# A change to a kernel

A Trainium2 kernel in raw Bass. Each change is traced through the code before it is run; then its result is given, and at the end why.

## The inputs

From the reference program:

~~~python
kernel_name = 'mk_dlrm_tower_d1_rec_r8_b34b01'
~~~

The reference program's inputs, by name, type and shape:

~~~text
r_dense_t: float32 [2048, 256]
ids: int32 [2048, 26]
tbl_0: float32 [1000, 64]
tbl_1: float32 [1000, 64]
tbl_2: float32 [1000, 64]
tbl_3: float32 [125000, 64]
tbl_4: float32 [12500, 64]
tbl_5: float32 [12500, 64]
tbl_6: float32 [12500, 64]
tbl_7: float32 [1000, 64]
tbl_8: float32 [12500, 64]
tbl_9: float32 [12500, 64]
tbl_10: float32 [1000, 64]
tbl_11: float32 [125000, 64]
tbl_12: float32 [125000, 64]
tbl_13: float32 [12500, 64]
tbl_14: float32 [12500, 64]
tbl_15: float32 [1000, 64]
tbl_16: float32 [1250, 64]
tbl_17: float32 [12500, 64]
tbl_18: float32 [1000, 64]
tbl_19: float32 [1000, 64]
tbl_20: float32 [1250, 64]
tbl_21: float32 [1000, 64]
tbl_22: float32 [1000, 64]
tbl_23: float32 [1250, 64]
tbl_24: float32 [1000, 64]
tbl_25: float32 [1250, 64]
W_top1: float32 [768, 512]
b_top1: float32 [512]
W_top2: float32 [512, 256]
b_top2: float32 [256]
W_top3: float32 [256, 1]
L0_rec_Wd: float32 [128, 256]
L0_rec_gd: float32 [128]
L0_rec_bd: float32 [128]
L0_rec_Ws: float32 [128, 64]
L0_rec_gs: float32 [128]
L0_rec_bs: float32 [128]
L0_rec_Wsi: float32 [32, 26]
L0_rec_gsi: float32 [32]
L0_rec_bsi: float32 [32]
L0_rec_Wl: float32 [512, 528]
L0_rec_gl: float32 [512]
L0_rec_bl: float32 [512]
~~~

## The kernel

This version passes the check below. Parts that the changes do not touch are left out, as marked.

~~~python
from contextlib import ExitStack
import numpy as np
import concourse.bass as bass
from concourse import mybir
F32 = mybir.dt.float32
F32R = mybir.dt.float32r
I32 = mybir.dt.int32
ALU = mybir.AluOpType
ACT = mybir.ActivationFunctionType
AX = mybir.AxisListType.X
EPS = 1e-5
VOCAB = [1000, 1000, 1000, 125000, 12500, 12500, 12500, 1000, 12500, 12500, 1000, 125000, 125000,
# ... lines 13 to 15 left out
D = 64
E = 128
NP = 32
DD = 256
ML = 512
USED = 384
H1, H2 = 512, 256
SQ = 4
GU = 8
SU = SQ * GU
UB = 4
SB = UB * SU
GB = UB * GU
NB = B // SB
NT = 13
PAIRS = (4, 3, 3, 3)
FIRST = (0, 4, 7, 10)
# ... lines 33 to 35 left out
SPAN = 6
UH = SU // 2
SLOTS = NP + 2
KC = 5
NK = 18
ZROW = NP * SLOTS
PACK = 384
# ... lines 43 to 50 left out
    at = [pair_at(p, k + 1) for k in range(NK) for p in range(NP)]
    taken, rows = set(), []
    for pair in at:
        if pair is None or pair in taken:
# ... lines 55 to 63 left out
def samples_of(t):
    return 128 * t // NF, (128 * t + 127) // NF
def parts_of_u(j):
    lo, hi = UH * j, UH * j + UH - 1
    parts = []
    for t in range(NT):
        first, last = samples_of(t)
        if first <= hi and last >= lo:
            parts.append((t, max(first, lo), min(last, hi)))
    assert parts[-1][0] < FIRST[j] + PAIRS[j]
    return parts
def dlrm_kernel(nc, a):
    scratch = nc.dram_tensor("products", (NB, UB, GU, 128, SLOTS), F32, kind="Internal").ap()
    with ExitStack() as ctx:
        def sb(name, shape, dt=F32):
            return ctx.enter_context(nc.sbuf_tensor(name, shape, dt))
        def pb(name):
            return ctx.enter_context(nc.psum_tensor(name, [128, 512], F32))
        def sem(name):
            return ctx.enter_context(nc.semaphore(name))
        eye = sb("eye", [128, 128])
# ... lines 85 to 93 left out
        bias_w = sb("bias_w", [128, E], F32R)
        bias_c = sb("bias_c", [128, SQ, SQ * NP], F32R)
# ... lines 96 to 99 left out
        wy_high = sb("wy_high", [128, E], F32R)
        wy_low = sb("wy_low", [128, E], F32R)
        gram = sb("gram", [128, 128])
# ... lines 103 to 106 left out
        wsi_c = sb("wsi_c", [128, NT * SPAN, NP])
# ... lines 108 to 115 left out
        b1z = sb("b1z", [128, 4])
        w2 = sb("w2", [128, 4, H2])
        b2 = sb("b2", [128, 2])
        w3 = sb("w3", [128, 2])
# ... lines 120 to 129 left out
        rows = sb("rows", [128, UB, GU, D])
        et = sb("et", [128, GU // 2, 128])
        prod = sb("prod", [128, GU, D])
        var_e = sb("var_e", [128, GU])
        var_g = sb("var_g", [128, GU])
        sd_e = sb("sd_e", [128, GU])
        rs_e = sb("rs_e", [128, GU])
        rows_n = sb("rows_n", [128, NT, 2, D])
        ut_high = sb("ut_high", [128, UH * NP], F32R)
        ut_low = sb("ut_low", [128, UH * NP], F32R)
        y_sq = sb("y_sq", [E, SU, NP])
        y_sum = sb("y_sum", [E, SU])
        y_sd = sb("y_sd", [E, SU])
        y_rs = sb("y_rs", [E, SU])
        feat = sb("feat", [E, UB, SU, SLOTS])
        zs = sb("zs", [128, 2, GU, SLOTS])
# ... lines 146 to 154 left out
        x_full = sb("x_full", [128, E])
        zb = sb("zb", [128, ZPAD])
        zc = sb("zc", [128, KC * 128])
        zt_high = sb("zt_high", [128, KC, 128], F32R)
        zt_low = sb("zt_low", [128, KC, 128], F32R)
        l_stat = sb("l_stat", [128, 6])
        l_mv = sb("l_mv", [128, 2])
        l_sd = sb("l_sd", [128, 1])
        l_rs = sb("l_rs", [128, 1])
        z_hat = sb("z_hat", [128, USED])
        hz = sb("hz", [128, 3, 128])
        h1 = sb("h1", [128, 4, 128])
        h2 = sb("h2", [128, 2, 128])
        y_row = sb("y_row", [1, NB, SB])
        eps_col = sb("eps_col", [128, 1])
        p_t, p_q, p_u, p_z, p_a, p_b = (pb(n) for n in ("p_t", "p_q", "p_u", "p_z", "p_a", "p_b"))
        p_y = ctx.enter_context(nc.psum_tensor("p_y", [128, 1024], F32))
        skew = zb[:, 3:3 + NP * (SLOTS + 1)].rearrange("b (p k) -> b p k", k=SLOTS + 1)
        plain = zb[:, 0:ZROW].rearrange("b (p c) -> b p c", c=SLOTS)
        diagonals = skew.rearrange("b p k -> b k p")
        slot_first = plain.rearrange("b p c -> b c p")
# ... lines 176 to 204 left out
        gathered = [sem(f"gathered{j}") for j in range(UB)]
        index_ready = sem("index_ready")
        et_put = sem("et_put")
        et_ready = sem("et_ready")
        q_done = sem("q_done")
        q_used = sem("q_used")
        var_summed = sem("var_summed")
        var_ready = sem("var_ready")
        sd_ready = sem("sd_ready")
        rs_ready = sem("rs_ready")
        rows_ready = sem("rows_ready")
        u_done = sem("u_done")
        ut_high_ready = sem("ut_high_ready")
        ut_low_ready = sem("ut_low_ready")
        y_done = sem("y_done")
        sq_ready = sem("sq_ready")
        y_summed = sem("y_summed")
        y_sd_ready = sem("y_sd_ready")
        y_rs_ready = sem("y_rs_ready")
        y_ready = sem("y_ready")
        z_done = sem("z_done")
        zs_ready = sem("zs_ready")
        z_stored = [sem(f"z_stored{m}") for m in range(2)]
        dense_x_in = sem("dense_x_in")
        dt_put = sem("dt_put")
        dt_ready = sem("dt_ready")
# ... lines 231 to 236 left out
        xt_ready = sem("xt_ready")
        zb_in = [sem(f"zb_in{quarter}") for quarter in range(UB)]
        read_begun = sem("read_begun")
        sum_put = sem("sum_put")
        zc_ready = sem("zc_ready")
        zt_done = sem("zt_done")
        zt_ready = sem("zt_ready")
        zt_low_ready = sem("zt_low_ready")
        pack_done = sem("pack_done")
        pack_ready = sem("pack_ready")
        l_done = sem("l_done")
        l_stat_ready = sem("l_stat_ready")
        l_var_ready = sem("l_var_ready")
        l_sd_ready = sem("l_sd_ready")
        l_rs_ready = sem("l_rs_ready")
        z_hat_ready = sem("z_hat_ready")
        hz_done = sem("hz_done")
        hz_ready = sem("hz_ready")
        h1_done = sem("h1_done")
        h1_half_done = sem("h1_half_done")
        h1_ready = sem("h1_ready")
        h2_done = sem("h2_done")
        h2_ready = sem("h2_ready")
# ... lines 260 to 279 stand in the diff
        FOLD = ((0, 1, 2), (3, 4))
        assert [c for chunks in FOLD for c in chunks] == list(range(KC))
        N_FIRST, N_X, N_TOP = 5, 3, 5
        block = ctx.enter_context(nc.Block())
        @block.sync
        def _(sp):
# ... lines 286 to 293 left out
            sp.dma_start(span_mask[:], a["span_mask"]).then_inc(wsi_in, 16)
            sp.dma_start(ids[:, 2:], a["ids"][:, 2:]).then_inc(ids_in, 16)
            dense = a["dense"].rearrange("(n b) d -> n b d", b=SB)
            def load_dense(i):
                sp.dma_start(dense_x[:], dense[i]).then_inc(dense_x_in, 16)
            def read_quarter(of, quarter):
# ... lines 300 to 308 stand in the diff
                        sp.wait_ge(dt_put, i + 1)
                        load_dense(i + 1)
                    if present(n, j)[2]:
                        of, quarter = (i - 1 if j < 2 else i), (j - 2) % UB
                        sp.wait_ge(zs_ready, UB * i + j - 1)
                        sp.dma_start(scratch[of, quarter].rearrange("g r c -> r g c"),
                                     zs[:, j % 2]).then_inc(z_stored[j % 2], 16)
                        if j < 2:
                            sp.wait_ge(z_stored[j % 2], 32 * i)
                            read_quarter(of, quarter)
                        if j == 3:
                            if layer:
                                sp.wait_ge(zc_ready, 2 * i)
                                sp.sem_inc(read_begun, 1)
                            for m in range(2):
                                sp.wait_ge(z_stored[m], 32 * i + 16)
                                read_quarter(of, m)
# ... lines 326 to 334 left out
            sp.wait_ge(et_put, 2)
            sp.dma_start(wl[:], a["Wl_rows"].rearrange("(c p) m -> p c m", p=128)).then_inc(wl_in, 16)
            def load_top():
                sp.dma_start(b1[:], a["b1"]).then_inc(top_weights_in, 16)
                sp.dma_start(w1[:, 3:5, :], a["W1"][ML:ML + DD, :].rearrange("(c p) m -> p c m", p=128)
                             ).then_inc(top_weights_in, 16)
# ... lines 341 to 347 stand in the diff
            sp.wait_ge(out_stored, 16)
        @block.gpsimd
        def _(pool):
            for n in range(NB):
                for j in range(UB):
                    k = UB * n + j
# ... lines 354 to 365 left out
        def _(pe):
            def hidden_1(n, m, chunks, out, start=True, stop=True):
                for c in chunks:
                    last = nc.tensor.matmul(out, w1[:, c, 128 * m:128 * m + 128],
                                            hz[:, c, :] if c < 3 else dt_all[:, n - 2, c - 3, :],
                                            start=start and c == chunks[0], stop=stop and c == chunks[-1])
                return last
            def turn_z_hat(i):
                pe.wait_ge(z_hat_ready, i - 1)
                for c in range(3):
                    last = nc.tensor.transpose(p_b[:, 128 * c:128 * c + 128], z_hat[:, 128 * c:128 * c + 128], eye[:])
                last.then_inc(hz_done, 1)
            def layer_matmuls(i, n):
                pe.wait_ge(zt_ready, i)
                pe.wait_ge(zt_low_ready, 2 * i - 1)
                if n == 1:
                    pe.wait_ge(top_ready, 1)
                for c in range(KC):
                    nc.tensor.matmul(p_b[:], zt_high[:, c, :], wk_low[:, c, :], start=c == 0, stop=False)
                for c in range(KC):
                    nc.tensor.matmul(p_b[:], zt_high[:, c, :], wk_high[:, c, :], start=False, stop=False)
                pe.wait_ge(zt_low_ready, 2 * i)
                for c in range(KC):
                    last = nc.tensor.matmul(p_b[:], zt_low[:, c, :], wk_high[:, c, :], start=False, stop=c == KC - 1)
                last.then_inc(l_done, 1)
# ... lines 391 to 394 left out
            nc.tensor.transpose(p_t[:, 0:E], wc_gs[:].rearrange("e h d -> e (h d)"), eye[:])
            nc.tensor.matmul(p_q[0:D, 0:D], wc[:], wc[:], start=True, stop=True)
            nc.tensor.matmul(p_q[D:2 * D, 0:D], wc[:], wc[:], start=True, stop=True).then_inc(wy_done, 1)
            pe.wait_ge(bs_picked, 1)
            nc.tensor.matmul(p_b[:, E:2 * E], bs_pick[:], eye[:], start=True, stop=True)
            pe.wait_ge(wsi_ready, 1)
# ... lines 401 to 409 stand in the diff
                        pe.wait_ge(gathered[j], 32 * PAIRS[j] * (i + 1))
                        after(pe, et_ready, k)
                        for m in range(PAIRS[j]):
                            last = nc.tensor.transpose(
                                p_t[:, 128 * m:128 * m + 128],
                                rows[:, j, 2 * m:2 * m + 2, :].rearrange("r g d -> r (g d)"), eye[:])
# ... lines 416 to 423 left out
                    if lag1:
# ... lines 425 to 428 left out
                        of = (j - 1) % UB
                        parts = parts_of_u(of)
# ... lines 431 to 437 left out
                        last.then_inc(u_done, 1)
                    if now:
                        pe.wait_ge(et_ready, k + 1)
                        after(pe, q_used, k)
                        for m in range(PAIRS[j]):
# ... lines 443 to 454 stand in the diff
                                                    start=c == 0, stop=c == 1)
                        last.then_inc(out_done, 1)
                    if lag1:
                        after(pe, y_ready, k - 1)
# ... lines 459 to 472 left out
                    if j == 3 and layer:
                        if n == 1:
                            pe.wait_ge(wk_summed, 1)
                        pe.wait_ge(zc_ready, 2 * i)
                        if units:
                            pe.wait_ge(xt_ready, i + 1)
# ... lines 479 to 486 stand in the diff
                        pe.wait_ge(x_weights_in, 16 * N_X)
                        for c in range(2):
                            last = nc.tensor.matmul(p_a[:, 0:E], dt[:, c, :], wd[:, c, :], start=c == 0, stop=c == 1)
                        last.then_inc(x_done, 1)
                    if lag2:
                        pe.wait_ge(y_ready, k - 1)
# ... lines 493 to 507 left out
                    if n == 0 and j >= 2:
                        if j == 2:
                            pe.wait_ge(bl_ready, 1)
                            pe.wait_ge(wl_in, 16)
                            pe.wait_ge(fold_ready, 1)
                        for c in FOLD[j - 2]:
# ... lines 514 to 529 stand in the diff
                                last = nc.tensor.matmul(p_b[:, 128 * m:128 * m + 128],
# ... lines 531 to 586 stand in the diff
                nc.scalar.activation(h1[:, m, :], of, ACT.Relu, bias=b1z[:, m:m + 1]).then_inc(h1_ready, 1)
            def relu_2(m, of):
                nc.scalar.activation(h2[:, m, :], of[:, 128 * m:128 * m + 128], ACT.Relu, bias=b2[:, m:m + 1]).then_inc(h2_ready, 1)
            def put_out(i, of):
                nc.scalar.copy(y_row[:, i - 2, :], of[0:1, 256:384]).then_inc(out_ready, 1)
# ... lines 592 to 600 stand in the diff
                        act.wait_ge(et_put, k + 1)
# ... lines 602 to 613 stand in the diff
                        act.wait_ge(u_done, k)
                        after(act, y_done, k - 1)
                        nc.scalar.copy(ut_high[:], p_u[:]).then_inc(ut_high_ready, 1)
                    if j == 3 and layer:
                        for quarter in range(UB):
                            act.wait_ge(zb_in[quarter], 16 * i)
                        act.wait_ge(sum_put, i)
                        after(act, pack_done, i - 1)
                        nc.scalar.copy(zc[:, 0:NK * NP].rearrange("b (k p) -> b k p", p=NP), diagonals[:, 0:NK, :]
# ... lines 623 to 639 stand in the diff
                        act.wait_ge(xt_done, i + 1)
# ... lines 641 to 652 stand in the diff
                        act.wait_ge(var_ready, k + 1)
                        m = 2 * PAIRS[j]
                        nc.scalar.activation(sd_e[:, 0:m], var_g[:, 0:m], ACT.Sqrt).then_inc(sd_ready, 1)
                    if j == 3 and layer:
                        act.wait_ge(zt_done, i)
# ... lines 658 to 670 left out
                    if j == 0 and units:
                        act.wait_ge(x_var_ready, i + 1)
                        nc.scalar.activation(x_sd[:], x_mv[:, 1:2], ACT.Sqrt, bias=eps_col[:]).then_inc(x_sd_ready, 1)
                    if n == 1 and j == 3:
                        act.wait_ge(top_ready, 1)
                    if (n, j) in ((0, 3), (1, 1)):
                        if n == 1:
                            act.wait_ge(wk_summed, 1)
# ... lines 679 to 711 stand in the diff
            nc.vector.tensor_tensor(index[:, 0, 0:PAIRS[0], :], ids[:, 1, 0:PAIRS[0], :], row_base[:, 0:PAIRS[0], :], ALU.add
                                    ).then_inc(index_ready, 1)
            nc.vector.tensor_tensor(index[:, 0, PAIRS[0]:, :], ids[:, 1, PAIRS[0]:, :], row_base[:, PAIRS[0]:, :], ALU.add
                                    ).then_inc(index_ready, 1)
            nc.vector.memset(eps_col[:], EPS).then_inc(prepared, 1)
            nc.vector.memset(gram[:], 0.0).then_inc(prepared, 1)
# ... lines 718 to 813 left out
            def normalize_layer(i):
                dve.wait_ge(l_done, i - 1)
                nc.vector.bn_stats(l_stat[:], p_b[:]).then_inc(l_stat_ready, 1)
                dve.wait_ge(top_weights_in, 16 * N_TOP)
                dve.wait_ge(l_stat_ready, i - 1)
                nc.vector.bn_aggr(l_mv[:], l_stat[:]).then_inc(l_var_ready, 1)
                dve.wait_ge(l_sd_ready, i - 1)
                nc.vector.reciprocal(l_rs[:], l_sd[:]).then_inc(l_rs_ready, 1)
# ... lines 822 to 833 stand in the diff
                        nc.vector.tensor_tensor(ut_low[:], p_u[:], ut_high[:].bitcast(F32), ALU.subtract).then_inc(ut_low_ready, 1)
                    if now:
                        dve.wait_ge(q_done, k + 1)
                        m = 2 * PAIRS[j]
                        nc.vector.tensor_tensor(prod[:, 0:m].rearrange("r g d -> r (g d)"), p_q[:, 0:D * m],
                                                rows[:, j, 0:m, :].rearrange("r g d -> r (g d)"), ALU.mult).then_inc(q_used, 1)
# ... lines 840 to 887 left out
                    if j == 3 and units:
                        after(dve, zc_ready, 2 * i)
                        nc.vector.tensor_reduce(skew[:, NP - 1:NP, 16], x_full[:], AX, ALU.add).then_inc(sum_put, 1)
                    if n == 0 and j == 1:
                        prepare_fold()
                    if n == 0 and 1 <= j < 3 or n == 1 and j == 0:
# ... lines 894 to 900 stand in the diff
    from concourse.bass_utils import run_bass_kernel_spmd as _run
    x = {k: np.asarray(v) for k, v in inputs.items()}
    pairs = interaction_rows()
    wl_cols = np.concatenate([x["L0_rec_Wl"].T, np.zeros((1, ML), np.float32)])
    first = np.array([r[1] for r in pairs]).reshape(KC, 128).T
# ... lines 906 to 908 left out
    at = np.arange(NT * 128)
# ... lines 910 to 964 left out
~~~

## The check

Each version is built for the chip and then run in the instruction-level simulator with its race detector on. The run must end, and the outputs must be finite and agree with the reference within bounds. A version can fail by a data race, a semaphore race, a deadlock, NaN or inf, wrong values, a read of memory that it has not written, or a refusal by the build. The simulator fills memory that was never written with NaN and refuses most reads of bytes that still belong to an earlier tile.

## Change 1, to the kernel above

~~~diff
--- before.py
+++ after.py
@@ -260,20 +260,21 @@
         out_done = sem("out_done")
         out_ready = sem("out_ready")
         out_stored = sem("out_stored")
+        zc_shared = sem("zc_shared")
+        h1_shared = sem("h1_shared")
+        h2_shared = sem("h2_shared")
         def after(eng, semaphore, count):
             if not isinstance(count, int) or count > 0:
                 eng.wait_ge(semaphore, count)
         def stages(n):
             return n < NB, 1 <= n <= NB, 2 <= n
-        def iterations(eng, body, peel=False):
-            body(0, 0)
-            body(1, 1)
-            with eng.Fori(2, NB - 1 if peel else NB) as i:
-                body(i, 2)
-            if peel:
-                body(NB - 1, NB - 1)
-            body(NB, NB)
-            body(NB + 1, NB + 1)
+        def iterations(eng, body, ending):
+            body(0, 0, range(UB))
+            body(1, 1, range(UB))
+            with eng.Fori(2, NB - 1) as i:
+                body(i, 2, range(UB))
+            body(NB - 1, NB - 1, range(UB - 1))
+            ending()
         def present(n, j):
             units, layer, _ = stages(n)
             return units, (layer if j < 1 else units), (layer if j < 2 else units)
@@ -300,9 +301,9 @@
                 sp.sem_inc(read_begun, 1)
                 sp.dma_start(zb[SU * quarter:SU * quarter + SU, 0:ZROW],
                              scratch[of, quarter].rearrange("g (s p) c -> (g s) (p c)", s=SQ)).then_inc(zb_in[quarter], 16)
-            def body(i, n):
+            def body(i, n, js):
                 units, layer, top = stages(n)
-                for j in range(UB):
+                for j in js:
                     if n == 0 and j == 3:
                         load_top()
                     if j == 2 and n < NB - 1:
@@ -341,7 +342,24 @@
                 sp.dma_start(w2[:], a["W2"].rearrange("(c p) m -> p c m", p=128)).then_inc(top_weights_in, 16)
                 sp.dma_start(b2[:], a["b2"]).then_inc(top_weights_in, 16)
                 sp.dma_start(w3[:], a["W3"]).then_inc(top_weights_in, 16)
-            iterations(sp, body, peel=True)
+            def store(of, quarter):
+                sp.wait_ge(zs_ready, UB * of + quarter + 1)
+                sp.dma_start(scratch[of, quarter].rearrange("g r c -> r g c"),
+                             zs[:, quarter % 2]).then_inc(z_stored[quarter % 2], 16)
+            def ending():
+                of = NB - 1
+                store(of, 1)
+                sp.wait_ge(zc_ready, 2 * of)
+                sp.sem_inc(read_begun, 1)
+                for m in range(2):
+                    sp.wait_ge(z_stored[m], 32 * of + 16)
+                    read_quarter(of, m)
+                store(of, 2)
+                store(of, 3)
+                for m in range(2):
+                    sp.wait_ge(z_stored[m], 32 * of + 32)
+                    read_quarter(of, 2 + m)
+            iterations(sp, body, ending)
             sp.wait_ge(out_ready, NB)
             sp.dma_start(a["out"].rearrange("(a b) c -> a (b c)", a=1),
                          y_row[:].rearrange("p n b -> p (n b)")).then_inc(out_stored, 16)
@@ -401,9 +419,9 @@
             nc.tensor.matmul(p_u[:, 0:SQ * NP], row_pick[:], wsi_c[:, 0:SQ, :].rearrange("r s p -> r (s p)"),
                              start=True, stop=True).then_inc(c_picked, 1)
             pe.wait_ge(units_ready, 1)
-            def body(i, n):
+            def body(i, n, js):
                 units, layer, top = stages(n)
-                for j in range(UB):
+                for j in js:
                     k = UB * i + j
                     now, lag1, lag2 = present(n, j)
                     if now:
@@ -443,12 +461,12 @@
                             last = nc.tensor.matmul(p_q[:, 128 * m:128 * m + 128], et[:, m, :], gram[:],
                                                     start=True, stop=True)
                         last.then_inc(q_done, 1)
-                    if j == 0 and top and n < NB:
+                    if j == 0 and top:
                         turn_z_hat(i)
                     if j == 2 and units:
                         pe.wait_ge(x_ready, i + 1)
                         nc.tensor.transpose(p_a[:, 128:256], x_full[:], eye[:]).then_inc(xt_done, 1)
-                    if j == 3 and top and n < NB:
+                    if j == 3 and top:
                         pe.wait_ge(h2_ready, 2 * (i - 1))
                         for c in range(2):
                             last = nc.tensor.matmul(p_b[0:1, 256:384], w3[:, c:c + 1], h2[:, c, :],
@@ -479,8 +497,7 @@
                         for c in range(KC - 1):
                             last = nc.tensor.transpose(p_a[:, 128 * c:128 * c + 128], zc[:, 128 * c:128 * c + 128], eye[:])
                         last.then_inc(zt_done, 1)
-                        if n < NB:
-                            after(pe, out_ready, i - 1)
+                        after(pe, out_ready, i - 1)
                         nc.tensor.transpose(p_b[:, PACK:PACK + 128], zc[:, 512:640], eye[:]).then_inc(pack_done, 1)
                     if j == 0 and units:
                         pe.wait_ge(dt_ready, 2 * (i + 1))
@@ -514,16 +531,16 @@
                             last = nc.tensor.matmul(p_b[:], fold[:, c, :], wl[:, c, :], start=c == 0, stop=c == KC - 1)
                         if j == 3:
                             last.then_inc(fold_done, 1)
-                    if j == 0 and top and n < NB:
+                    if j == 0 and top:
                         pe.wait_ge(dt_ready, 2 * (i - 1))
                         pe.wait_ge(hz_ready, i - 1)
                         for m in range(2):
                             hidden_1(i, m, (0, 1, 2, 3, 4), p_b[:, 128 * m:128 * m + 128])
-                    if j == 1 and top and n < NB:
+                    if j == 1 and top:
                         for m in range(2, 4):
                             last = hidden_1(i, m, (0, 1, 2, 3, 4), p_b[:, 128 * m:128 * m + 128])
                         last.then_inc(h1_done, 1)
-                    if j == 2 and top and n < NB:
+                    if j == 2 and top:
                         pe.wait_ge(h1_ready, 4 * (i - 1))
                         for m in range(2):
                             for c in range(4):
@@ -531,56 +548,145 @@
                                                         w2[:, c, 128 * m:128 * m + 128], h1[:, c, :],
                                                         start=c == 0, stop=c == 3)
                         last.then_inc(h2_done, 1)
-                    if j == 0 and n == NB:
-                        layer_matmuls(NB - 1, NB - 1)
-                    if j == 1 and n == NB:
-                        turn_z_hat(NB)
-                        pe.wait_ge(dt_ready, 2 * NB)
-                        pe.wait_ge(hz_ready, NB - 1)
-                        for m in range(4):
-                            last = hidden_1(NB, m, (0, 1, 2, 3, 4), p_y[:, 128 * m:128 * m + 128])
-                        last.then_inc(h1_done, 1)
-                    if j == 2 and n == NB:
-                        pe.wait_ge(h1_ready, 4 * (NB - 1))
-                        for m in range(2):
-                            for c in range(4):
-                                last = nc.tensor.matmul(p_y[:, 512 + 128 * m:640 + 128 * m],
-                                                        w2[:, c, 128 * m:128 * m + 128], h1[:, c, :],
-                                                        start=c == 0, stop=c == 3)
-                        last.then_inc(h2_done, 1)
-                    if j == 3 and n == NB:
-                        pe.wait_ge(h2_ready, 2 * (NB - 1))
-                        for c in range(2):
-                            last = nc.tensor.matmul(p_u[0:1, 256:384], w3[:, c:c + 1], h2[:, c, :], start=c == 0, stop=c == 1)
-                        last.then_inc(out_done, 1)
-                    if j == 3 and layer and n != NB - 1:
+                    if j == 3 and layer:
                         layer_matmuls(i, n)
-                    if j == 0 and n == NB + 1:
-                        for m in range(4):
-                            hidden_1(NB + 1, m, (3, 4), p_y[:, 512 * (m // 2) + 128 * (m % 2):512 * (m // 2) + 128 * (m % 2) + 128],
-                                     start=m % 2 == 0, stop=False)
-                        turn_z_hat(NB + 1)
-                        pe.wait_ge(hz_ready, NB)
-                        for m in range(4):
-                            last = hidden_1(NB + 1, m, (0, 1, 2),
-                                            p_y[:, 512 * (m // 2) + 128 * (m % 2):512 * (m // 2) + 128 * (m % 2) + 128],
-                                            start=False, stop=m % 2 == 1)
-                            if m % 2 == 1:
-                                last.then_inc(h1_half_done, 1)
-                    if j == 2 and n == NB + 1:
-                        pe.wait_ge(h1_ready, 4 * NB)
-                        for m in range(2):
-                            for c in range(4):
-                                last = nc.tensor.matmul(p_q[:, 128 * m:128 * m + 128],
-                                                        w2[:, c, 128 * m:128 * m + 128], h1[:, c, :],
-                                                        start=c == 0, stop=c == 3)
-                        last.then_inc(h2_done, 1)
-                    if j == 3 and n == NB + 1:
-                        pe.wait_ge(h2_ready, 2 * NB)
-                        for c in range(2):
-                            last = nc.tensor.matmul(p_u[0:1, 256:384], w3[:, c:c + 1], h2[:, c, :], start=c == 0, stop=c == 1)
-                        last.then_inc(out_done, 1)
-            iterations(pe, body, peel=True)
+            def partial_sums(of, parts, first):
+                for at, (t, lo, hi) in enumerate(parts):
+                    w = SPAN * t - samples_of(t)[0]
+                    last = nc.tensor.matmul(
+                        p_u[:, NP * (lo - UH * of):NP * (hi + 1 - UH * of)],
+                        rows_n[:, t, :, :].rearrange("r h d -> r (h d)"),
+                        wsi_c[:, w + lo:w + hi + 1, :].rearrange("r s p -> r (s p)"),
+                        start=first and at == 0, stop=parts[at] == parts_of_u(of)[-1], skip_group_check=True)
+                return last
+            def bias_of_y(half_at):
+                for h in range(2):
+                    nc.tensor.matmul(half_at[h], bias_w[D * h:D * h + D, :],
+                                     bias_c[D * h:D * h + D].rearrange("r s c -> r (s c)"),
+                                     start=True, stop=False)
+            def high_of_y(half_at):
+                for w in (wy_low, wy_high):
+                    for h in range(2):
+                        nc.tensor.matmul(half_at[h], w[D * h:D * h + D, :],
+                                         ut_high[D * h:D * h + D, :], start=False, stop=False)
+            def low_of_y(half_at):
+                for h in range(2):
+                    last = nc.tensor.matmul(half_at[h], wy_high[D * h:D * h + D, :],
+                                            ut_low[D * h:D * h + D, :], start=False, stop=True)
+                last.then_inc(y_done, 1)
+            def products(unit, last_of_y):
+                pe.wait_ge(y_ready, last_of_y)
+                pe.wait_ge(zs_ready, unit)
+                for g in range(GU):
+                    for s in range(SQ):
+                        f = feat[:, unit % UB, GU * s + g, :]
+                        last = nc.tensor.matmul(p_z[32 * s:32 * s + 32, SLOTS * g:SLOTS * g + SLOTS],
+                                                f[:, 2:SLOTS], f, start=True, stop=True)
+                last.then_inc(z_done, 1)
+            def turn_products(c, out):
+                return nc.tensor.transpose(out, zc[:, 128 * c:128 * c + 128], eye[:])
+            def hidden_1_half(n, half, chunks, start, stop):
+                for m in (2 * half, 2 * half + 1):
+                    last = hidden_1(n, m, chunks, p_y[:, 512 * half + 128 * (m % 2):512 * half + 128 * (m % 2) + 128],
+                                    start=start and m % 2 == 0, stop=stop and m % 2 == 1)
+                return last
+            def hidden_2(m, c):
+                return nc.tensor.matmul(p_q[:, 128 * m:128 * m + 128], w2[:, c, 128 * m:128 * m + 128], h1[:, c, :],
+                                        start=c == 0, stop=c == 3)
+            def result(out):
+                for c in range(2):
+                    last = nc.tensor.matmul(out, w3[:, c:c + 1], h2[:, c, :], start=c == 0, stop=c == 1)
+                last.then_inc(out_done, 1)
+            def ending():
+                i, k = NB - 1, UB * NB - 1
+                in_p_y = (p_y[:, 0:512], p_y[:, 512:1024])
+                in_p_t_p_q = (p_t[:], p_q[:])
+                pe.wait_ge(gathered[3], 32 * PAIRS[3] * NB)
+                pe.wait_ge(et_ready, k)
+                for m in range(PAIRS[3]):
+                    last = nc.tensor.transpose(
+                        p_t[:, 128 * m:128 * m + 128],
+                        rows[:, 3, 2 * m:2 * m + 2, :].rearrange("r g d -> r (g d)"), eye[:])
+                last.then_inc(et_put, 1)
+                pe.wait_ge(rows_ready, k)
+                pe.wait_ge(ut_low_ready, k - 1)
+                partial_sums(2, parts_of_u(2)[:2], True)
+                pe.wait_ge(et_ready, k + 1)
+                pe.wait_ge(q_used, k)
+                for m in range(PAIRS[3]):
+                    last = nc.tensor.matmul(p_q[:, 128 * m:128 * m + 128], et[:, m, :], gram[:], start=True, stop=True)
+                last.then_inc(q_done, 1)
+                partial_sums(2, parts_of_u(2)[2:], False).then_inc(u_done, 1)
+                pe.wait_ge(y_ready, k - 1)
+                bias_of_y(in_p_y)
+                pe.wait_ge(zc_ready, 2 * i - 1)
+                pe.wait_ge(xt_ready, NB)
+                for c in range(KC - 1):
+                    last = turn_products(c, p_a[:, 128 * c:128 * c + 128])
+                last.then_inc(zt_done, 1)
+                pe.wait_ge(ut_high_ready, k)
+                high_of_y(in_p_y)
+                pe.wait_ge(ut_low_ready, k)
+                low_of_y(in_p_y)
+                products(k - 2, k - 1)
+                pe.wait_ge(h2_ready, 2 * (i - 1))
+                result(p_b[0:1, 256:384])
+                pe.wait_ge(rows_ready, k + 1)
+                partial_sums(3, parts_of_u(3), True).then_inc(u_done, 1)
+                pe.wait_ge(q_used, k + 1)
+                bias_of_y(in_p_t_p_q)
+                pe.wait_ge(zc_ready, 2 * i)
+                pe.wait_ge(out_ready, i - 1)
+                turn_products(KC - 1, p_b[:, PACK:PACK + 128]).then_inc(pack_done, 1)
+                pe.wait_ge(ut_high_ready, k + 1)
+                high_of_y(in_p_t_p_q)
+                pe.wait_ge(ut_low_ready, k + 1)
+                low_of_y(in_p_t_p_q)
+                layer_matmuls(i, i)
+                products(k - 1, k)
+                hidden_1_half(NB, 0, (3, 4), True, False)
+                hidden_1_half(NB, 1, (3, 4), True, False)
+                products(k, k + 2)
+                turn_z_hat(NB)
+                pe.wait_ge(hz_ready, NB - 1)
+                for half in range(2):
+                    hidden_1_half(NB, half, (0, 1, 2), False, True).then_inc(h1_half_done, 1)
+                for c in range(4):
+                    pe.wait_ge(h1_ready, 4 * (NB - 2) + c + 1)
+                    hidden_2(0, c)
+                for c in range(4):
+                    last = hidden_2(1, c)
+                last.then_inc(h2_done, 1)
+                hidden_1_half(NB + 1, 0, (3, 4), True, False)
+                hidden_1_half(NB + 1, 1, (3, 4), True, False)
+                pe.wait_ge(h2_ready, 2 * (NB - 1))
+                result(p_u[0:1, 256:384])
+                for c in range(KC - 1):
+                    if c == 0:
+                        pe.wait_ge(zc_ready, 2 * i + 1)
+                    if c == 2:
+                        pe.wait_ge(zc_shared, 1)
+                    last = turn_products(c, p_a[:, 128 * c:128 * c + 128])
+                last.then_inc(zt_done, 1)
+                pe.wait_ge(zc_ready, 2 * i + 3)
+                turn_products(KC - 1, p_b[:, PACK:PACK + 128]).then_inc(pack_done, 1)
+                layer_matmuls(NB, NB)
+                turn_z_hat(NB + 1)
+                pe.wait_ge(hz_ready, NB)
+                for half in range(2):
+                    hidden_1_half(NB + 1, half, (0, 1, 2), False, True).then_inc(h1_half_done, 1)
+                for half in range(2):
+                    pe.wait_ge(h1_ready, 4 * (NB - 1) + half + 1)
+                    pe.wait_ge(h1_shared, half + 1)
+                    for m in range(2):
+                        for c in (2 * half, 2 * half + 1):
+                            last = nc.tensor.matmul(p_q[:, 128 * m:128 * m + 128], w2[:, c, 128 * m:128 * m + 128], h1[:, c, :],
+                                                    start=c == 0 and m == 0, stop=c == 3 and m == 1)
+                last.then_inc(h2_done, 1)
+                pe.wait_ge(h2_ready, 2 * (NB - 1) + 1)
+                pe.wait_ge(h2_shared, 1)
+                result(p_u[0:1, 256:384])
+            iterations(pe, body, ending)
         @block.scalar
         def _(act):
             def relu_1(m, of):
@@ -592,9 +698,9 @@
             act.wait_ge(units_ready, 1)
             nc.scalar.activation(x_sd[:], eps_col[:], ACT.Sqrt).then_inc(table_loaded, 1)
             act.wait_ge(table_loaded, 1)
-            def body(i, n):
+            def body(i, n, js):
                 units, layer, top = stages(n)
-                for j in range(UB):
+                for j in js:
                     k = UB * i + j
                     now, lag1, lag2 = present(n, j)
                     if now:
@@ -602,12 +708,12 @@
                         after(act, q_done, k)
                         nc.scalar.copy(et[:, 0:PAIRS[j], :].rearrange("d m r -> d (m r)"), p_t[:, 0:128 * PAIRS[j]]
                                        ).then_inc(et_ready, 1)
-                    if j == 3 and top and n < NB:
+                    if j == 3 and top:
                         act.wait_ge(h2_done, i - 1)
                         after(act, out_done, i - 2)
                         relu_2(0, p_b)
                         relu_2(1, p_b)
-                    if j == 0 and top and n < NB:
+                    if j == 0 and top:
                         act.wait_ge(l_var_ready, i - 1)
                         nc.scalar.activation(l_sd[:], l_mv[:, 1:2], ACT.Sqrt, bias=eps_col[:]).then_inc(l_sd_ready, 1)
                     if lag1:
@@ -623,17 +729,12 @@
                                        ).then_inc(zc_ready, 1)
                         nc.scalar.copy(zc[:, NK * NP:].rearrange("b (k p) -> b k p", p=NP), slot_first[:, 0:2, :]
                                        ).then_inc(zc_ready, 1)
-                    if j == 3 and n == NB:
-                        act.wait_ge(h2_done, NB - 1)
-                        after(act, out_done, NB - 2)
-                        relu_2(0, p_y[:, 512:])
-                        relu_2(1, p_y[:, 512:])
                     if j == 0 and units:
                         act.wait_ge(dt_put, i + 1)
                         after(act, x_done, i)
                         nc.scalar.copy(dt[:].rearrange("d c b -> d (c b)"), p_a[:, 0:DD]).then_inc(dt_ready, 1)
                         nc.scalar.copy(dt_all[:, i].rearrange("d c b -> d (c b)"), p_a[:, 0:DD]).then_inc(dt_ready, 1)
-                    if j == 0 and top and n < NB:
+                    if j == 0 and top:
                         act.wait_ge(hz_done, i - 1)
                         nc.scalar.copy(hz[:].rearrange("d c b -> d (c b)"), p_b[:, 0:USED]).then_inc(hz_ready, 1)
                     if j == 2 and units:
@@ -641,12 +742,12 @@
                         after(act, z_done, UB * i)
                         nc.scalar.copy(feat[:].rearrange("e u (s g) c -> e c u g s", s=SQ)[:, 0],
                                        p_a[:, 128:256].rearrange("e (u g s) -> e u g s", s=SQ, u=UB)).then_inc(xt_ready, 1)
-                    if j == 2 and top and n < NB:
+                    if j == 2 and top:
                         act.wait_ge(h1_done, i - 1)
                         after(act, h2_done, i - 2)
                         for m in range(4):
                             relu_1(m, p_b[:, 128 * m:128 * m + 128])
-                    if j == 3 and top and n < NB:
+                    if j == 3 and top:
                         act.wait_ge(out_done, i - 1)
                         put_out(i, p_b)
                     if now:
@@ -679,33 +780,85 @@
                         for c in range(KC - 1) if n == 0 else (KC - 1,):
                             act.wait_ge(wk_ready, c + 1)
                             nc.scalar.copy(wk_high[:, c, :], wk[:, c, :]).then_inc(wk_high_ready, 1)
-                    if j == 1 and n == NB or j == 0 and n == NB + 1:
-                        act.wait_ge(l_var_ready, i - 1)
-                        nc.scalar.activation(l_sd[:], l_mv[:, 1:2], ACT.Sqrt, bias=eps_col[:]).then_inc(l_sd_ready, 1)
-                        act.wait_ge(hz_done, i - 1)
-                        nc.scalar.copy(hz[:].rearrange("d c b -> d (c b)"), p_b[:, 0:USED]).then_inc(hz_ready, 1)
-                    if j == 2 and n == NB:
-                        act.wait_ge(h1_done, NB - 1)
-                        after(act, h2_done, NB - 2)
-                        for m in range(4):
-                            relu_1(m, p_y[:, 128 * m:128 * m + 128])
-                    if j == 3 and n == NB:
-                        act.wait_ge(out_done, NB - 1)
-                        put_out(NB, p_u)
-                    if j == 2 and n == NB + 1:
-                        act.wait_ge(h1_half_done, 1)
-                        relu_1(0, p_y[:, 0:128])
-                        relu_1(1, p_y[:, 128:256])
-                        act.wait_ge(h1_half_done, 2)
-                        relu_1(2, p_y[:, 512:640])
-                        relu_1(3, p_y[:, 640:768])
-                    if j == 3 and n == NB + 1:
-                        act.wait_ge(h2_done, NB)
-                        relu_2(0, p_q)
-                        relu_2(1, p_q)
-                        act.wait_ge(out_done, NB)
-                        put_out(NB + 1, p_u)
-            iterations(act, body)
+            def ending():
+                i, k = NB - 1, UB * NB - 1
+                act.wait_ge(et_put, k + 1)
+                act.wait_ge(q_done, k)
+                nc.scalar.copy(et[:, 0:PAIRS[3], :].rearrange("d m r -> d (m r)"), p_t[:, 0:128 * PAIRS[3]]
+                               ).then_inc(et_ready, 1)
+                for quarter in range(UB):
+                    act.wait_ge(zb_in[quarter], 16 * i)
+                act.wait_ge(sum_put, i)
+                act.wait_ge(pack_done, i - 1)
+                nc.scalar.copy(zc[:, 0:NK * NP].rearrange("b (k p) -> b k p", p=NP), diagonals[:, 0:NK, :]
+                               ).then_inc(zc_ready, 1)
+                act.wait_ge(u_done, k)
+                act.wait_ge(y_done, k - 1)
+                nc.scalar.copy(ut_high[:], p_u[:]).then_inc(ut_high_ready, 1)
+                act.wait_ge(var_ready, k + 1)
+                m = 2 * PAIRS[3]
+                nc.scalar.activation(sd_e[:, 0:m], var_g[:, 0:m], ACT.Sqrt).then_inc(sd_ready, 1)
+                act.wait_ge(h2_done, i - 1)
+                act.wait_ge(out_done, i - 2)
+                relu_2(0, p_b)
+                relu_2(1, p_b)
+                nc.scalar.copy(zc[:, NK * NP:].rearrange("b (k p) -> b k p", p=NP), slot_first[:, 0:2, :]
+                               ).then_inc(zc_ready, 1)
+                act.wait_ge(zt_done, i)
+                act.wait_ge(l_done, i - 1)
+                nc.scalar.copy(zt_high[:, 0:4, :].rearrange("r c b -> r (c b)"), p_a[:]).then_inc(zt_ready, 1)
+                act.wait_ge(y_done, k)
+                act.wait_ge(y_summed, k - 1)
+                nc.scalar.activation(y_sq[:].rearrange("e b p -> e (b p)"), p_y[:], ACT.Square).then_inc(sq_ready, 1)
+                act.wait_ge(out_done, i - 1)
+                put_out(i, p_b)
+                act.wait_ge(z_done, k - 1)
+                act.wait_ge(z_stored[1], 16 * 2 * i)
+                nc.scalar.copy(zs[:, 1].rearrange("r g c -> r (g c)"), p_z[:, 0:GU * SLOTS]).then_inc(zs_ready, 1)
+                act.wait_ge(u_done, k + 1)
+                nc.scalar.copy(ut_high[:], p_u[:]).then_inc(ut_high_ready, 1)
+                act.wait_ge(y_summed, k)
+                nc.scalar.activation(y_sd[:], y_sum[:], ACT.Sqrt, bias=eps_col[:], scale=1.0 / NP).then_inc(y_sd_ready, 1)
+                act.wait_ge(y_done, k + 1)
+                for h, at in ((0, p_t), (1, p_q)):
+                    nc.scalar.activation(y_sq[:, UH * h:UH * h + UH].rearrange("e b p -> e (b p)"), at[:], ACT.Square
+                                         ).then_inc(sq_ready, 1)
+                act.wait_ge(y_summed, k + 2)
+                nc.scalar.activation(y_sd[:], y_sum[:], ACT.Sqrt, bias=eps_col[:], scale=1.0 / NP).then_inc(y_sd_ready, 1)
+                act.wait_ge(z_done, k)
+                act.wait_ge(z_stored[0], 16 * (2 * NB - 1))
+                nc.scalar.copy(zs[:, 0].rearrange("r g c -> r (g c)"), p_z[:, 0:GU * SLOTS]).then_inc(zs_ready, 1)
+                act.wait_ge(z_done, k + 1)
+                act.wait_ge(z_stored[1], 16 * (2 * NB - 1))
+                nc.scalar.copy(zs[:, 1].rearrange("r g c -> r (g c)"), p_z[:, 0:GU * SLOTS]).then_inc(zs_ready, 1)
+                def norm_and_turn(n):
+                    act.wait_ge(l_var_ready, n)
+                    nc.scalar.activation(l_sd[:], l_mv[:, 1:2], ACT.Sqrt, bias=eps_col[:]).then_inc(l_sd_ready, 1)
+                    act.wait_ge(hz_done, n)
+                    nc.scalar.copy(hz[:].rearrange("d c b -> d (c b)"), p_b[:, 0:USED]).then_inc(hz_ready, 1)
+                norm_and_turn(NB - 1)
+                for quarter in range(UB):
+                    act.wait_ge(zb_in[quarter], 16 * NB)
+                act.wait_ge(sum_put, NB)
+                act.wait_ge(pack_done, i)
+                nc.scalar.copy(zc[:, 0:256].rearrange("b (k p) -> b k p", p=NP), diagonals[:, 0:8, :]).then_inc(zc_ready, 1)
+                nc.scalar.copy(zc[:, 512:NK * NP].rearrange("b (k p) -> b k p", p=NP), diagonals[:, 16:NK, :]).then_inc(zc_ready, 1)
+                nc.scalar.copy(zc[:, NK * NP:].rearrange("b (k p) -> b k p", p=NP), slot_first[:, 0:2, :]
+                               ).then_inc(zc_ready, 1)
+                act.wait_ge(out_done, NB - 1)
+                put_out(NB, p_u)
+                act.wait_ge(zt_done, NB)
+                act.wait_ge(l_done, NB - 1)
+                nc.scalar.copy(zt_high[:, 0:4, :].rearrange("r c b -> r (c b)"), p_a[:]).then_inc(zt_ready, 1)
+                norm_and_turn(NB)
+                for half in range(2):
+                    act.wait_ge(h1_half_done, 3 + half)
+                    relu_1(2 * half, p_y[:, 512 * half:512 * half + 128])
+                act.wait_ge(h2_done, NB)
+                relu_2(0, p_q)
+                act.wait_ge(out_done, NB)
+                put_out(NB + 1, p_u)
+            iterations(act, body, ending)
         @block.vector
         def _(dve):
             dve.wait_ge(ids_first_in, 16)
@@ -822,12 +975,12 @@
                 dve.wait_ge(l_rs_ready, i - 1)
                 nc.vector.tensor_scalar(z_hat[:], p_b[:, 0:USED], l_mv[:, 0:1], l_rs[:], ALU.subtract, ALU.mult
                                 ).then_inc(z_hat_ready, 1)
-            def body(i, n):
+            def body(i, n, js):
                 units, layer, top = stages(n)
-                for j in range(UB):
+                for j in js:
                     k = UB * i + j
                     now, lag1, _ = present(n, j)
-                    if j == 0 and top and n < NB or j == 1 and n == NB or j == 0 and n == NB + 1:
+                    if j == 0 and top:
                         normalize_layer(i)
                     if lag1:
                         dve.wait_ge(ut_high_ready, k)
@@ -894,7 +1047,89 @@
                         prepare_layers(j - 1 if n == 0 else 2)
                     if n == 1 and 1 <= j < 3:
                         prepare_layers(j + 2)
-            iterations(dve, body)
+            def lower_turned(n):
+                dve.wait_ge(pack_done, n)
+                dve.wait_ge(l_done, n - 1)
+                nc.vector.tensor_copy(zt_high[:, KC - 1, :], p_b[:, PACK:PACK + 128]).then_inc(pack_ready, 1)
+                dve.wait_ge(pack_ready, n)
+                nc.vector.tensor_tensor(zt_low[:, KC - 1, :], p_b[:, PACK:PACK + 128],
+                                        zt_high[:, KC - 1, :].bitcast(F32), ALU.subtract).then_inc(zt_low_ready, 1)
+                dve.wait_ge(zt_ready, n)
+                nc.vector.tensor_tensor(zt_low[:, 0:KC - 1, :].rearrange("r c b -> r (c b)"), p_a[:],
+                                        zt_high[:, 0:KC - 1, :].rearrange("r c b -> r (c b)").bitcast(F32),
+                                        ALU.subtract).then_inc(zt_low_ready, 1)
+            def relu_by_dve(out, of, bias):
+                return nc.vector.tensor_scalar(out, of, bias, 0.0, ALU.add, ALU.max)
+            def ending():
+                i, k = NB - 1, UB * NB - 1
+                m = 2 * PAIRS[3]
+                dve.wait_ge(q_done, k + 1)
+                nc.vector.tensor_tensor(prod[:, 0:m].rearrange("r g d -> r (g d)"), p_q[:, 0:D * m],
+                                        rows[:, 3, 0:m, :].rearrange("r g d -> r (g d)"), ALU.mult).then_inc(q_used, 1)
+                dve.wait_ge(q_used, k + 1)
+                nc.vector.tensor_reduce(var_e[:, 0:m], prod[:, 0:m], AX, ALU.add).then_inc(var_summed, 1)
+                dve.wait_ge(var_summed, k + 1)
+                nc.vector.tensor_scalar(var_g[:, 0:m], var_e[:, 0:m], 0.0, EPS, ALU.max, ALU.add).then_inc(var_ready, 1)
+                dve.wait_ge(ut_high_ready, k)
+                nc.vector.tensor_tensor(ut_low[:], p_u[:], ut_high[:].bitcast(F32), ALU.subtract).then_inc(ut_low_ready, 1)
+                dve.wait_ge(sd_ready, k + 1)
+                nc.vector.reciprocal(rs_e[:, 0:m], sd_e[:, 0:m]).then_inc(rs_ready, 1)
+                dve.wait_ge(rs_ready, k + 1)
+                dve.wait_ge(u_done, k)
+                nc.vector.tensor_tensor(
+                    rows_n[:, FIRST[3]:FIRST[3] + PAIRS[3]].rearrange("r t h d -> r (t h) d"), rows[:, 3, 0:m, :],
+                    rs_e[:, 0:m].unsqueeze(2).to_broadcast([128, m, D]), ALU.mult).then_inc(rows_ready, 1)
+                lower_turned(i)
+                dve.wait_ge(ut_high_ready, k + 1)
+                nc.vector.tensor_tensor(ut_low[:], p_u[:], ut_high[:].bitcast(F32), ALU.subtract).then_inc(ut_low_ready, 1)
+                dve.wait_ge(sq_ready, k)
+                nc.vector.tensor_reduce(y_sum[:], y_sq[:], AX, ALU.add).then_inc(y_summed, 1)
+                dve.wait_ge(y_sd_ready, k)
+                nc.vector.reciprocal(y_rs[:], y_sd[:]).then_inc(y_rs_ready, 1)
+                for h in range(2):
+                    dve.wait_ge(sq_ready, k + 1 + h)
+                    nc.vector.tensor_reduce(y_sum[:, UH * h:UH * h + UH],
+                                            y_sq[:, UH * h:UH * h + UH], AX, ALU.add).then_inc(y_summed, 1)
+                dve.wait_ge(y_rs_ready, k)
+                dve.wait_ge(z_done, k - UB)
+                nc.vector.tensor_tensor(feat[:, 2, :, 2:SLOTS], p_y[:].rearrange("e (b p) -> e b p", p=NP),
+                                        y_rs[:].unsqueeze(2).to_broadcast([E, SU, NP]), ALU.mult).then_inc(y_ready, 1)
+                dve.wait_ge(y_sd_ready, k + 1)
+                dve.wait_ge(y_ready, k)
+                nc.vector.reciprocal(y_rs[:], y_sd[:]).then_inc(y_rs_ready, 1)
+                dve.wait_ge(y_rs_ready, k + 1)
+                dve.wait_ge(z_done, k + 1 - UB)
+                for h, at in ((0, p_t), (1, p_q)):
+                    b = slice(UH * h, UH * h + UH)
+                    nc.vector.tensor_tensor(feat[:, 3, b, 2:SLOTS], at[:].rearrange("e (b p) -> e b p", p=NP),
+                                            y_rs[:, b].unsqueeze(2).to_broadcast([E, UH, NP]), ALU.mult).then_inc(y_ready, 1)
+                normalize_layer(NB)
+                dve.wait_ge(zc_ready, 2 * i)
+                nc.vector.tensor_reduce(skew[:, NP - 1:NP, 16], x_full[:], AX, ALU.add).then_inc(sum_put, 1)
+                dve.wait_ge(h2_done, NB - 2)
+                for half in range(2):
+                    dve.wait_ge(h1_half_done, 1 + half)
+                    for n in (2 * half, 2 * half + 1):
+                        at = 512 * half + 128 * (n % 2)
+                        relu_by_dve(h1[:, n, :], p_y[:, at:at + 128], b1z[:, n:n + 1]).then_inc(h1_ready, 1)
+                dve.wait_ge(out_done, NB - 2)
+                dve.wait_ge(h2_done, NB - 1)
+                for n in range(2):
+                    relu_by_dve(h2[:, n, :], p_q[:, 128 * n:128 * n + 128], b2[:, n:n + 1]).then_inc(h2_ready, 1)
+                for quarter in range(UB):
+                    dve.wait_ge(zb_in[quarter], 16 * NB)
+                dve.wait_ge(zt_done, i)
+                nc.vector.tensor_copy(zc[:, 256:512].rearrange("b (k p) -> b k p", p=NP), diagonals[:, 8:16, :]
+                                      ).then_inc(zc_shared, 1)
+                lower_turned(NB)
+                normalize_layer(NB + 1)
+                for half in range(2):
+                    dve.wait_ge(h1_half_done, 3 + half)
+                    at = 512 * half + 128
+                    relu_by_dve(h1[:, 2 * half + 1, :], p_y[:, at:at + 128], b1z[:, 2 * half + 1:2 * half + 2]).then_inc(h1_shared, 1)
+                dve.wait_ge(h2_done, NB)
+                relu_by_dve(h2[:, 1, :], p_q[:, 128:256], b2[:, 1:2]).then_inc(h2_shared, 1)
+            iterations(dve, body, ending)
 _TABLES = [f"tbl_{f}" for f in range(NF)]
 def kernel(**inputs):
     import concourse.bacc as _bacc
~~~

### Trace

1. Hunks in order.
 - Semaphores `zc_shared`, `h1_shared` and `h2_shared` are added. `iterations` becomes body 0, body 1, Fori 2..NB-2, body NB-1 with j = 0..2, then `ending()`.
 - SP: `store` and `ending` take over the last stores (`zs`, `z_stored`) and the last reads (`zb`, `zb_in`).
 - PE: the n = NB and NB+1 branches are removed. `ending` writes p_t, p_q, p_u, p_y, p_z, p_a and p_b.
 - ACT: the tail is rewritten, with `zc` filled in three pieces and h1 and h2 only in part.
 - DVE: the tail is rewritten, with `lower_turned`, `relu_by_dve`, a share of `zc`, of h1 and of h2.

2. SP counts, with i = NB-1 and k = 4NB-1. The body stops after j = 2, which stored quarter 0 of i, so `z_stored[0]` reaches 32i+16. `store(of, 1)` waits zs_ready 4i+2 = k-1, which is the ACT copy after `z_done, k-1`. Quarters 2 and 3 wait for k and k+1. Each earlier increment is waited for before the next store on that semaphore (`32 * of + 16` before `store(of, 2)`), so neither `z_stored` semaphore mixes two flights.

3. Can the reads into `zb` overrun the earlier copies? SP waits `zc_ready, 2 * of` first, and both ACT copies of that round have finished by then. The DVE sum lands at column 3+31·35+16 = 1104, beyond ZROW = 1088, so the DMA does not touch it.

4. PE opening. The p_t transposes wait et_ready k, p_u waits ut_low_ready k-1, and p_q waits q_used k. `partial_sums(2, ...)` starts the bank once, and the p_q matmuls in between use another bank. Y of unit k-1 goes to the two p_y banks after y_ready k-1. Y of unit k goes to p_t and p_q after et_ready k+1 and q_used k+1. The old contents are consumed in each case.

5. Does the early `pe.wait_ge(zc_ready, 2 * i - 1)` read unwritten `zc`? The first ACT copy covers columns 0:576, and four transposes read 0:512. Chunk 4 waits for 2i. That closes.

6. Deadlock around pack i. DVE `lower_turned(i)` needs pack_done i.
 - PE before that needs rows_ready k+1, which DVE issues earlier, and out_ready i-1.
 - ACT `put_out` needs y_done k and out_done i-1. PE issues both before pack, and `result(p_b...)` needs only the earlier relu_2.
 - ACT ut_high k+1 needs u_done k+1, which is also issued before pack.
 There is no cycle.

7. The Y chain. sq_ready is k for unit k-1, then k+1 and k+2 for the halves. y_summed follows as k, k+1, k+2, and ACT waits for k+2 before rewriting y_sd. y_ready runs k, then k+1 and k+2. `products(k, k + 2)` waits for both halves, and zs_ready k frees p_z. The counts agree.

8. The zc shares for NB. ACT writes 0:256, 512:576 and 576:640 (zc_ready 2i+1 to 2i+3), and DVE writes 256:512 (`zc_shared`). PE waits at c = 0, at c = 2 and before chunk 4, so all 640 columns have a writer. ACT waits pack_done i and DVE waits zt_done i for the old readers. Both wait for all four `zb_in` at 16·NB.

9. h1 and h2 for NB. Body counts end at 4(NB-2) and 2(NB-2). DVE then adds four and two, after h2_done NB-2 and out_done NB-2, each of which follows PE's waits on the ACT increments. Two incrementing engines are therefore ordered. DVE reads p_y bank 0 while PE may write bank 1; the halves lie in separate banks.

10. Accumulation in `hidden_1_half`: start comes only at the even m, so the odd m finds its bits clear and overwrites. The Trainium skill's PSUM page allows one `first_mm` per bank with disjoint columns. The last hidden_2 (`start=c == 0 and m == 0`) follows the same form.

11. The final NB+1 half, after `h1_half_done` reaches 3:
 - ACT: `act.wait_ge(h1_half_done, 3 + half)`, then `relu_1(2 * half, p_y[:, 512 * half:512 * half + 128])`.
 - DVE: `dve.wait_ge(h1_half_done, 3 + half)`, then `at = 512 * half + 128` and `relu_by_dve(... p_y[:, at:at + 128] ...)`.
 For half 0 ACT reads p_y columns 0:128 and DVE reads 128:256. Both lie in the first 512-column bank, on all 128 partitions. Is there a wait between them? Both are released by the same PE increment. ACT increments `h1_ready` and DVE increments `h1_shared`; only PE waits on these. Nothing orders the two reads. Half 1 repeats this in the second bank.

12. The same happens in p_q after `h2_done` NB. ACT `relu_2(0, p_q)` reads 0:128 and DVE `relu_by_dve(h2[:, 1, :], p_q[:, 128:256], ...)` reads the same bank, both released by one increment.

13. Are disjoint reads harmless? The Trainium skill's PSUM page says that two different engines on one bank and quadrant at once collide, ScalarE-read with VectorE-read at disjoint columns included, with an error and wrong data. The columns therefore do not close it. Other shared reads seen are ordered: p_u by `ut_high_ready`, p_a by `zt_ready`, p_b by `l_var_ready` and `hz_done`. Even disjoint columns of p_b are guarded by `pe.wait_ge(out_ready, i - 1)`.

14. Rest of the tail. The second `result(p_u...)` follows put_out(NB), because ACT's zt_high comes after it and PE waited zt_ready NB. out_ready ends at NB. `relu_by_dve` takes one PSUM input, a [128,1] scalar and an immediate, which is legal.

15. Weighing: counts, values and progress agree throughout. The remaining fault is the unordered ACT and DVE use of one PSUM bank, met first in p_y at half 0 and again in p_q. Whether the detector treats two reads as a conflict is the doubt. By the bank rule, a PSUM bank conflict is the forecast.

Verdict before the run: it fails with a data race (chance of passing: 44 in 100).

### Result

The version failed with a data race.

~~~text
PsumBankConflict: PSUM bank conflict (core 0): Activation READ(p_y) and the earlier DVE READ(p_y) both use PSUM bank 6, partitions 0-31, and nothing orders them: the earlier instruction is DVE instruction #871 and engine Activation is only synchronized with DVE instructions through #870.
Prior Instruction I-3945 : DVE TensorScalarPtr wait:S[h1_half_done]>=3 out=[dt.float32@h1_set+128:[[512, 128], [1, 128]]] in=[dt.float32@p_y_set+128:[[1024, 128], [1, 128]], dt.float32@b1z_set+1:[[4, 128], [1, 1]], 0] op0=AluOpType.add reverse0=False op1=AluOpType.max reverse1=False apply_transpose=False is_tensor_scalar_addr=False is_scalar_tensor_tensor=False is_tensor_tensor_scan=False negate_second_output=False  update:S[h1_shared]++1
Current Instruction I-3350 : ACT Activation wait:S[h1_half_done]>=3 out=[dt.float32@h1_set:[[512, 128], [1, 128]]] in=[dt.float32@p_y_set:[[1024, 128], [1, 128]], dt.float32@b1z_set:[[4, 128], [1, 1]], 1, 0] func=ActivationFunctionType.Relu  update:S[h1_ready]++1
Prior Instruction Traceback:
  File 
~~~

## Trying a fix

Step 11 found it: DVE's read of `p_y` 128:256 and ACT's of 0:128, both released at `h1_half_done` 3, share bank 6. Half 1 and step 12's `p_q` repeat it. Giving each engine its own bank supplies separation and keeps the sharing, which an added wait would serialise.

~~~diff
--- before.py
+++ after.py
@@ -677,10 +677,12 @@
                     hidden_1_half(NB + 1, half, (0, 1, 2), False, True).then_inc(h1_half_done, 1)
                 for half in range(2):
-                    pe.wait_ge(h1_ready, 4 * (NB - 1) + half + 1)
-                    pe.wait_ge(h1_shared, half + 1)
-                    for m in range(2):
+                    if half == 0:
+                        pe.wait_ge(h1_ready, 4 * (NB - 1) + 2)
+                    else:
+                        pe.wait_ge(h1_shared, 2)
+                    for m, at in ((0, p_q), (1, p_t)):
                         for c in (2 * half, 2 * half + 1):
-                            last = nc.tensor.matmul(p_q[:, 128 * m:128 * m + 128], w2[:, c, 128 * m:128 * m + 128], h1[:, c, :],
-                                                    start=c == 0 and m == 0, stop=c == 3 and m == 1)
+                            last = nc.tensor.matmul(at[:, 128 * m:128 * m + 128], w2[:, c, 128 * m:128 * m + 128], h1[:, c, :],
+                                                    start=c == 0, stop=c == 3)
                 last.then_inc(h2_done, 1)
                 pe.wait_ge(h2_ready, 2 * (NB - 1) + 1)
@@ -852,7 +854,7 @@
                 nc.scalar.copy(zt_high[:, 0:4, :].rearrange("r c b -> r (c b)"), p_a[:]).then_inc(zt_ready, 1)
                 norm_and_turn(NB)
-                for half in range(2):
-                    act.wait_ge(h1_half_done, 3 + half)
-                    relu_1(2 * half, p_y[:, 512 * half:512 * half + 128])
+                act.wait_ge(h1_half_done, 3)
+                for m in range(2):
+                    relu_1(m, p_y[:, 128 * m:128 * m + 128])
                 act.wait_ge(h2_done, NB)
                 relu_2(0, p_q)
@@ -1124,10 +1126,10 @@
                 lower_turned(NB)
                 normalize_layer(NB + 1)
-                for half in range(2):
-                    dve.wait_ge(h1_half_done, 3 + half)
-                    at = 512 * half + 128
-                    relu_by_dve(h1[:, 2 * half + 1, :], p_y[:, at:at + 128], b1z[:, 2 * half + 1:2 * half + 2]).then_inc(h1_shared, 1)
+                dve.wait_ge(h1_half_done, 4)
+                for n in (2, 3):
+                    at = 512 + 128 * (n - 2)
+                    relu_by_dve(h1[:, n, :], p_y[:, at:at + 128], b1z[:, n:n + 1]).then_inc(h1_shared, 1)
                 dve.wait_ge(h2_done, NB)
-                relu_by_dve(h2[:, 1, :], p_q[:, 128:256], b2[:, 1:2]).then_inc(h2_shared, 1)
+                relu_by_dve(h2[:, 1, :], p_t[:, 128:256], b2[:, 1:2]).then_inc(h2_shared, 1)
             iterations(dve, body, ending)
 _TABLES = [f"tbl_{f}" for f in range(NF)]
~~~

ACT now reads only the first bank of `p_y` and then `p_q`; DVE reads only the second and then `p_t`. `p_t` is free, because PE has waited for `y_ready` k+2 and `zs_ready` k. Each bank gets its own start at c = 0. PE's waits match two increments of `h1_ready` and two of `h1_shared`. A fault later in the tail could still show, but the printed counts agree. Chance of passing: 88 in 100.

The patched version passed the check.

The pass confirms that separate banks close the conflict, at half 0 and in the places that the first run never reached. It tested the hunks only together, and not on a chip. The patch cures the fault and keeps the sharing. It gives up the split within each half: DVE starts at `h1_half_done` 4, and PE's chunks 0 and 1 wait for both ACT results. No other place to mend is seen.

## Why change 1 failed

The rule is the PSUM page's of the Trainium skill: two engines that use one bank and quadrant must be ordered, even for reads at disjoint columns. Before the change ACT alone did the last `relu_1` and `relu_2` calls, so these reads were all by one engine and the rule of two engines did not apply to them.

On a chip the results would suffer if the reads overlap in time: that page reports `PSUM_COLLISION` and wrong values in part of what colliding reads return. This kernel was not run on a chip, so whether the reads would overlap there is open.

The trace in hindsight. The forecast was right. Step 11 decided it, step 13 supplied the rule, and the result settles the doubt that step 15 left open, since the checker counts two reads as a conflict. The second place, in step 12, was not reached by the failing run; the patched version does not have it, because one half of layer two goes to `p_t`. One count is false: step 9 says "Body counts end at 4(NB-2) and 2(NB-2)". The body at NB-1 stops after j = 2, so `relu_2` ends there at 2(NB-3), and the two increments in ACT's `ending` bring it to 2(NB-2). The 4(NB-2) stands.

To carry over. When a change splits work on PSUM between two engines, map each access to its 2 KiB bank and its 32-partition quadrants. Where the two engines share both, look for waits that order them, directly or through a third engine, even where both only read disjoint columns.
